# A change to a kernel

A Trainium2 kernel in raw Bass. Each change is traced through the code before it is run; then its result is given, and at the end why.

## The inputs

From the reference program:

~~~python
kernel_name = 'mk_seq_postln_d2_jaxref_r8_128fe3'
~~~

The reference program's inputs, by name, type and shape:

~~~text
L0_attn_x: float32 [16, 256, 128]
L0_attn_Wqkv: float32 [128, 384]
L0_attn_Wproj: float32 [128, 128]
L0_attn_bproj: float32 [128]
L0_attn_q_scale: float32 [8]
L0_attn_k_scale: float32 [8]
L0_ffn_gate_w: float32 [16, 128]
L0_ffn_w1: float32 [16, 128, 512]
L0_ffn_w2: float32 [16, 512, 128]
L1_attn_Wq: float32 [128, 128]
L1_attn_Wk: float32 [128, 128]
L1_attn_Wv: float32 [128, 1024]
L1_attn_Wo: float32 [1024, 128]
L1_ffn_cn_w1: float32 [128, 128]
L1_ffn_cn_b1: float32 [128]
L1_ffn_cn_w2: float32 [128, 64]
L1_ffn_cn_b2: float32 [64]
L1_ffn_cn_w3: float32 [64, 32]
L1_ffn_cn_b3: float32 [32]
L1_ffn_cn_w4: float32 [32, 1]
L1_ffn_cn_b4: float32 [1]
L1_ffn_gc_w1: float32 [128, 64]
L1_ffn_gc_b1: float32 [64]
L1_ffn_gc_w2: float32 [64, 32]
L1_ffn_gc_b2: float32 [32]
L1_ffn_gc_w3: float32 [32, 1]
L1_ffn_gc_b3: float32 [1]
L1_ffn_adaptive_range: float32 [1]
~~~

## The kernel

This version passes the check below. Parts that the changes do not touch are left out, as marked.

~~~python
from contextlib import ExitStack
import concourse.bass as bass
from concourse import mybir
FP32 = mybir.dt.float32
BF16 = mybir.dt.bfloat16
I32 = mybir.dt.int32
U32 = mybir.dt.uint32
ALU = mybir.AluOpType
ACT = mybir.ActivationFunctionType
AX = mybir.AxisListType
P = 128
B, N, C = 16, 256, 128
NB = N // P
T = B * N
H, HD = 16, 8
DV = 64
PAIRS = H // 2
QUADS = H // 4
# ... lines 19 to 28 left out
        self.eng, self.sem, self.per_batch = eng, sem, per_batch
# ... lines 30 to 39 left out
def at_least(eng, sem, value):
    if not isinstance(value, int) or value > 0:
        eng.wait_ge(sem, value)
# ... lines 43 to 45 left out
    for sem, value in waits:
# ... lines 47 to 57 left out
def real(b):
    return not isinstance(b, int) or 0 <= b < B
# ... lines 60 to 75 left out
def constants(nc, k, gate_w, q_scale, k_scale):
    with ExitStack() as ctx:
        sb = lambda name, shape, dt: ctx.enter_context(nc.sbuf_tensor(name, shape, dt))
        sem = lambda name: ctx.enter_context(nc.semaphore(name))
# ... lines 80 to 90 left out
        def _(sp):
            sp.dma_start(gate_rows[:, :], gate_w).then_inc(loaded, 16)
            sp.dma_start(k["qks"][:, :], q_scale[None, :].broadcast_to([P, HD])).then_inc(loaded, 16)
            sp.dma_start(ks[:, :], k_scale[None, :].broadcast_to([P, HD])).then_inc(loaded, 16)
        @block.gpsimd
        def _(pool):
            pool.memset(k["ident"][:, :], 0.0).then_inc(filled, 1)
# ... lines 98 to 103 left out
            pool.affine_select(out=k["ident"][:, :], in_=k["ident"][:, :], compare_op=ALU.not_equal, fill=1.0,
# ... lines 105 to 113 left out
        def _(pe):
            pe.wait_ge(loaded, 48)
            pe.wait_ge(cut, 1)
            pe.transpose(gps[:, :], gate_rows[:, :], k["ident"][0:E, 0:E]).then_inc(gate_turned, 1)
        @block.vector
        def _(dve):
# ... lines 120 to 127 left out
            s.did(dve.tensor_copy(k["ident_bf"][:, :], k["ident"][:, :]))
# ... lines 129 to 143 left out
def l0_layer(nc, k, x, Wqkv, Wproj, bproj, w1, w2, x1_d, disp_d):
    SC = 4 * N
    CHUNKS = QUADS * NB
# ... lines 147 to 152 left out
    with ExitStack() as ctx:
        sb = lambda name, shape, dt: ctx.enter_context(nc.sbuf_tensor("l0_" + name, shape, dt))
        pb = lambda name, shape, dt: ctx.enter_context(nc.psum_tensor("l0_" + name, shape, dt))
        sem = lambda name: ctx.enter_context(nc.semaphore("l0_" + name))
        two = range(2)
# ... lines 158 to 174 left out
        vpad = [sb(f"vpad{i}", [P, NB, QUADS * VQ], FP32) for i in two]
        probs = [sb(f"probs{i}", [P, SC], FP32) for i in range(RING)]
        o_sb = sb("o_sb", [P, 2 * N], FP32)
        rden = sb("rden", [P, NB * H], FP32)
# ... lines 179 to 221 left out
        NORM, SPLIT, ATT, LN, POW, GATE, RANK = 17 + 2 * NB, 2, 2, 1 + 2 * NB + NB, 2, 6, 14
        CONTEXT_AT, GATES_AT = 1, 4
        STATS = 1 + 2 * NB
        V_OUT = NB
# ... lines 226 to 270 left out
        def _(pe):
            ident, ident_bf = k["ident"], k["ident_bf"]
# ... lines 273 to 300 left out
            def step(b, hb, p):
                o = 1 - p
                for c in range(CHUNKS):
                    if c < CHUNKS - 1 and real(b):
                        scores(b, p, c + 1)
                    if c == 6 and real(b + 2):
                        pe.wait_ge(norm_step, (b + 3) * NORM)
                        for n in range(2 * NB):
                            s, j = divmod(n, NB)
                            last = pe.transpose(ps_a[0][:, n * P:(n + 1) * P], qkn[p][:, j, s * C:(s + 1) * C], ident[:, :])
                        last.then_inc(qkT_ps, 1)
                    if c == 0 and real(b + 2):
# ... lines 313 to 315 left out
                        for j in range(NB):
                            last = pe.transpose(ps_a[0][:, j * P:(j + 1) * P], xin[p][:, j, :], ident[:, :])
# ... lines 318 to 327 left out
                    if c == CONTEXT_AT and real(b - 1):
                        pe.wait_ge(o_out, b)
                        at_least(pe, rank_step, (b - 3) * RANK + 2)
                        for q in range(NB):
                            for t in range(2):
                                last = pe.transpose(ps_b[:, (2 * q + t) * P:(2 * q + t + 1) * P],
                                                    o_sb[:, t * N + q * P:t * N + (q + 1) * P], ident[:, :])
# ... lines 335 to 337 left out
                    if c == CONTEXT_AT + 1 and real(b - 1):
                        pe.wait_ge(att_step, b * ATT)
                        for j in range(NB):
                            last = pe.transpose(ps_b[:, j * P:(j + 1) * P], att[:, j * C:(j + 1) * C], ident[:, :])
# ... lines 342 to 350 left out
                    if c == GATES_AT and real(b - 2):
# ... lines 352 to 354 left out
                        for j in range(NB):
                            last = pe.transpose(ps_b[:, j * P:(j + 1) * P], x1[p][:, j, :], ident[:, :])
# ... lines 357 to 383 left out
        def _(act):
            act.dma_start(b_proj[:, :], bproj[None, :].broadcast_to([P, C])).then_inc(w_in, 16)
# ... lines 386 to 395 left out
            def step(b, hb, p):
                o = 1 - p
                for c in range(CHUNKS):
# ... lines 399 to 434 left out
                    if c == CHUNKS - 1 and real(b + 1):
# ... lines 436 to 439 left out
                        for j in range(NB):
                            dst = vpad[o][:, j, :].rearrange("p (q g w) -> p q g w", q=QUADS, w=VW)
                            act.activation(dst[:, :, 0:8:2, 0:HD],
                                           ps_a[1][:, j * C:(j + 1) * C].rearrange("p (q g w) -> p q g w", q=QUADS, w=HD),
# ... lines 444 to 446 left out
        def _(dve):
# ... lines 448 to 450 left out
            dve.tensor_copy(w_val[:, :].rearrange("p (q r w) -> p q r w", q=QUADS, r=2),
                            w_qkv[:, 2 * C:3 * C].rearrange("p (r q w) -> p q r w", q=QUADS, r=2)).then_inc(w_val_set, 1)
# ... lines 453 to 458 left out
            over = lambda a, n: a.unsqueeze(2).broadcast_to([P, a.shape[1], n])
            each = lambda a: a.unsqueeze(1).broadcast_to([P, NB, a.shape[1]])
# ... lines 461 to 513 left out
            def routes(b, hb, p):
                s = route
                slot, limit = picked[:, :, 0], picked[:, :, 1]
                s.did(dve.tensor_tensor(choices[:, :, :, :], slots[:, :, :, :],
                                        hot[:, :, :].unsqueeze(2).broadcast_to([P, NB, 2, E]), ALU.mult))
# ... lines 519 to 540 left out
            def step(b, hb, p):
                o = 1 - p
                if real(b - 1):
# ... lines 544 to 546 left out
                    s.did(dve.reciprocal(rden[:, :], ctxs[:, :, HD]))
                    s.wait()
                    at_least(dve, attT_ps, b - 1)
                    s.did(dve.tensor_tensor(att[:, :].rearrange("p (n w) -> p n w", w=HD), ctxs[:, :, 0:HD],
                                            over(rden[:, :], HD), ALU.mult))
# ... lines 552 to 565 left out
                if real(b + 2):
# ... lines 567 to 570 left out
                    for j in range(NB):
                        scale = nr_t[:, 2 * H * j:2 * H * (j + 1)].rearrange("p (s h) -> p s h", h=H // 2)
                        s.did(dve.tensor_tensor(qkn[p][:, j, :].rearrange("p (s w h) -> p s h w", s=4, h=H // 2),
                                                ps_a[j][:, 0:2 * C].rearrange("p (s h w) -> p s h w", s=4, w=HD),
                                                scale.unsqueeze(3).broadcast_to([P, 4, H // 2, HD]), ALU.mult))
                    s.wait()
                    for j in range(NB):
                        kn = qkn[p][:, j, C:2 * C].rearrange("p (r w h) -> p r w h", r=2, h=H // 2)
                        s.did(dve.tensor_tensor(kn, kn, k["qks"][:, :].unsqueeze(1).unsqueeze(3).broadcast_to([P, 2, HD, H // 2]),
# ... lines 580 to 615 left out
        def _(pool):
# ... lines 617 to 621 left out
            for i in two:
                ones = vpad[i][:, :, :].rearrange("p j (q g w) -> p (j q) g w", q=QUADS, w=VW)[:, :, 0:8:2, HD]
                pool.memset(ones, 1.0).then_inc(v_ones, 1)
            def step(b, hb, p):
                o = 1 - p
                if real(b):
# ... lines 628 to 630 left out
                    pool.tensor_tensor(xr[p][:, :, :], xr[p][:, :, :],
                                       b_proj[:, :].unsqueeze(1).broadcast_to([P, NB, C]), ALU.add).then_inc(xr_step, 1)
# ... lines 633 to 650 left out
def second_layer_weights(sb):
    C2, C4 = C // 2, C // 4
    return {
        "w_qk_in": sb("w_qk_in", [P, 2 * C], FP32), "w_v": sb("w_v", [P, H * DV], FP32),
        "w_o": sb("w_o", [P, PAIRS, C], FP32),
        "sums": sb("sums", [P, QUADS, 32], FP32),
# ... lines 657 to 664 left out
def load_second_layer(pool, k, a, cleared, loaded):
    load = lambda dst, src: pool.dma_start(dst, src).then_inc(loaded, 16)
    column, repeated = (lambda v: v.unsqueeze(1)), (lambda v: v[None, :].broadcast_to([P, 1]))
# ... lines 668 to 673 left out
    for j in range(QUADS):
        pool.memset(k["sums"][:, j, j:32:QUADS], 1.0).then_inc(cleared, 1)
# ... lines 676 to 678 left out
    for u, half in enumerate(a["L1_attn_Wo"].rearrange("(u i d) c -> u d i c", u=2, d=DV)):
        load(k["w_o"][u * DV:(u + 1) * DV, :, :], half)
# ... lines 681 to 698 left out
    pool.wait_ge(cleared, 3 + QUADS)
def experts(nc, k, a, disp_d, eout_d):
    TILES = [(t, min(P, CAP - t)) for t in range(0, CAP, P)]
    FULL = CAP // P
    with ExitStack() as ctx:
        sb = lambda name, shape, dt: ctx.enter_context(nc.sbuf_tensor("ex_" + name, shape, dt))
        pb = lambda name, shape, dt: ctx.enter_context(nc.psum_tensor("ex_" + name, shape, dt))
        sem = lambda name: ctx.enter_context(nc.semaphore("ex_" + name))
        two = range(2)
# ... lines 708 to 721 left out
        real = lambda e: not isinstance(e, int) or 0 <= e < E
# ... lines 723 to 751 left out
        def _(pe):
            def step(e, he, q):
# ... lines 754 to 766 left out
                if real(e + 2):
                    pe.wait_ge(xe_in[p], (half(2) + 1) * LOADS)
                    at_least(pe, xeT_sb, e + 2)
                    for t, n in TILES:
                        last = pe.transpose(ps_x[:, t:t + n], xe[p][0:n, t // P, :], k["ident"][0:n, 0:n])
# ... lines 772 to 814 left out
def second_layer(nc, k, rden_d, x1_d, eout_d, out):
    PRE = 8
    CYCLES, HALVES, GROUPS, GB = 3, 2, 4, 4
    RUNS = CYCLES * HALVES
    W = GB * P
    HB = GROUPS * GB
# ... lines 821 to 824 left out
    with ExitStack() as ctx:
        sb = lambda name, shape, dt: ctx.enter_context(nc.sbuf_tensor("l1_" + name, shape, dt))
        pb = lambda name, shape, dt: ctx.enter_context(nc.psum_tensor("l1_" + name, shape, dt))
        sem = lambda name: ctx.enter_context(nc.semaphore("l1_" + name))
        two = range(2)
# ... lines 830 to 843 left out
        rest = sb("rest", [P, 2 * N], FP32)
        q_ring, k_ring = k["q_ring"], k["k_ring"]
        all_values = sb("values", [P, 2, NB, H * DV], FP32)
        values = [all_values[:, i, :, :] for i in two]
        neg_max = sb("neg_max", [P, 3, 2, 2, 4], BF16)
        max_rows = [sb(f"max_rows{i}", [8, N], BF16) for i in two]
        all_probs = sb("probs", [P, P_RING, 2, 2 * N], FP32)
        probs = [all_probs[:, i, :, :] for i in range(P_RING)]
        ctxs = [sb(f"ctx{i}", [P, PAIRS, N], FP32) for i in two]
        rden = sb("rden", [P, N], FP32)
        rrep = sb("rrep", [P, 2, QUADS, N], FP32)
        y3 = sb("y3", [P, NB, C], FP32)
        by_key = pb("by_key", [P, 2, 512], FP32)
        by_query = pb("by_query", [P, 2, 512], FP32)
        ps_c = pb("ps_c", [P, 2, N], FP32)
        ps_v = pb("ps_v", [P, 512], FP32)
        ps_d = pb("ps_d", [P, 512], FP32)
        ps_m = pb("ps_m", [P, 512], FP32)
        w_turned = sem("w_turned")
        index_set, fetched, xa_in = sem("index_set"), [sem(f"fetched{i}") for i in two], [sem(f"xa_in{i}") for i in two]
        x2_step, pow2, pow3, x3_step = (sem(n) for n in ("x2_step", "pow2", "pow3", "x3_step"))
        xT_ps, xT_sb, qk_ps, hi_sb, split_step, lo_sb = (sem(n) for n in ("xT_ps", "xT_sb", "qk_ps", "hi_sb", "split_step", "lo_sb"))
        stacks_in = [sem(f"stacks_in{i}") for i in range(RINGS)]
        v_ps, v_sb = sem("v_ps"), sem("v_sb")
        query_ps, max_done, combined, rows_ps, rows_sb = (sem(n) for n in ("query_ps", "max_done", "combined", "rows_ps", "rows_sb"))
        rows_in = [sem(f"rows_in{i}") for i in two]
        key_ps, p_sb, masked, ctx_ps, ctx_sb, sum_ps = (sem(n) for n in ("key_ps", "p_sb", "masked", "ctx_ps", "ctx_sb", "sum_ps"))
        rden_sb, rden_out, rrep_in, divided, wo_ps = (sem(n) for n in ("rden_sb", "rden_out", "rrep_in", "divided", "wo_ps"))
        x3 = k["x3"]
        cur = k["w_both"][:, :, :, :].rearrange("p i k (b c) -> p (i k b) c", c=C)
        twisted = all_probs[:, :, :, :].rearrange("p i u (b c) -> p (i u b) c", c=C)
        result = all_values[:, :, :, :].rearrange("p i j (b c) -> p (i j b) c", c=C)
# ... lines 876 to 881 stand in the diff
        h2 = [sb(f"h2_{i}", [P, W], FP32) for i in two]
        h3 = sb("h3", [P, W], FP32)
        tanh_t = sb("tanh_t", [P, HB], FP32)
        coupling = sb("coupling", [P, CYCLES, ALL], FP32)
        product = sb("product", [P, HB], FP32)
        context_sum = sb("context_sum", [P, HALVES, BATCHES], FP32)
        gh1, gh2 = sb("gh1", [F2, BATCHES], FP32), sb("gh2", [F3, BATCHES], FP32)
        tanh_g = sb("tanh_g", [P, BATCHES], FP32)
        base = sb("base", [P, HALVES, BATCHES], FP32)
        crossed = sb("crossed", [P, 2, ALL], FP32)
        straight = sb("straight", [P, 2, ALL], FP32)
        both, squares = sb("both", [P, 2, HB], FP32), sb("squares", [P, 2, HB], FP32)
        moments = sb("moments", [P, 2, ALL], FP32)
        mean_t, mean_sq = sb("mean_t", [P, ALL], FP32), sb("mean_sq", [P, ALL], FP32)
        var, rstd = sb("var", [P, HB], FP32), sb("rstd", [P, HB], FP32)
        factors, shift = sb("factors", [P, 2, ALL], FP32), sb("shift", [P, ALL], FP32)
        ps_t = [by_query[:, i, :] for i in two]
        ps_1 = [ps_m[:, :], by_key[:, 0, :]]
        ps_2 = [by_key[:, 1, :], ps_c[:, :, :].rearrange("p e n -> p (e n)")]
        ps_3, ps_z = ps_d[:, :], ps_d[:, 0:HB]
        ps_g = [ps_d[:, 0:BATCHES], ps_v[:, 0:BATCHES]]
        t_ps, x3T_sb, h1_ps, h1_sb = (sem(n) for n in ("t_ps", "x3T_sb", "h1_ps", "h1_sb"))
        h2_ps, h2_sb, h3_ps, h3_sb, z_ps, tanh_sb = (sem(n) for n in ("h2_ps", "h2_sb", "h3_ps", "h3_sb", "z_ps", "tanh_sb"))
        setup, summed, g_ps, g_sb, base_set = (sem(n) for n in ("setup", "summed", "g_ps", "g_sb", "base_set"))
        twisted_set, moment_step, couple_step = (sem(n) for n in ("twisted_set", "moment_step", "couple_step"))
# ... lines 907 to 912 stand in the diff
        ACT_BLOCKS = 3
        block = ctx.enter_context(nc.Block())
        turned = ps_m[0:8, :].bitcast(BF16)[:, 0:N]
        X2, X3, SPLIT, POW, V_OUT = 4 * NB, 1 + 3 * NB, 2, 2, 2 * NB
        ring_full = lambda b: (b // RINGS + 1) * 16 * SLOT_LOADS
        def rows(dram, b):
            return dram[b * N:(b + 1) * N, :].rearrange("(j p) c -> p j c", p=P)
        def steps(step):
            for b in range(-4, B + 2):
                step(b)
        @block.sync
        def _(sp):
            def rows_to_stack(b, half):
                sp.wait_ge(rows_sb, b * 2 + half + 1)
                for u in two:
                    row = 64 * u + 63
# ... lines 929 to 935 stand in the diff
                    at_least(sp, divided, (b - 1) * QUADS)
                    src = rden_d[b % 2].rearrange("(u e r) n -> u e r n", u=2, e=2)
                    for u in two:
                        sp.dma_start(rrep[u * DV:(u + 1) * DV, :, :, :],
                                     src[u, :, 0:QUADS, :].unsqueeze(0).broadcast_to([DV, 2, QUADS, N])).then_inc(rrep_in, 16)
                if real(b + 4):
                    at_least(sp, x2_step, (b + 2) * X2 + NB)
                    sp.dma_start(xa[b % 2][:, :, :], rows(x1_d, b + 4)).then_inc(xa_in[b % 2], 16)
                if real(b + 2):
                    i = (b + 2) % RINGS
                    at_least(sp, key_ps, (b + 3 - RINGS) * PRE)
                    sp.wait_ge(hi_sb, b + 3)
                    load_slots(sp, 0, parts[b % 2], q_ring[i], k_ring[i], stacks_in[i])
                    sp.wait_ge(split_step, (b + 3) * SPLIT)
                    load_slots(sp, 1, parts[b % 2], q_ring[i], k_ring[i], stacks_in[i])
                    sp.wait_ge(lo_sb, b + 3)
                    load_slots(sp, 2, parts[b % 2], q_ring[i], k_ring[i], stacks_in[i])
                if real(b + 1):
                    rows_to_stack(b + 1, 0)
                    rows_to_stack(b + 1, 1)
            steps(step)
            for g in range(HALVES * GROUPS):
                sp.wait_ge(normed[g], 1)
                sp.dma_start(out[g * W:(g + 1) * W, :].rearrange("(j p) c -> p j c", p=P),
                             result[:, g * GB:(g + 1) * GB, :]).then_inc(stored, 16)
            sp.wait_ge(stored, 16 * HALVES * GROUPS)
        @block.tensor
        def _(pe):
            ident, ident_bf = k["ident"], k["ident_bf"]
            pe.wait_ge(w_turned, 1)
            def x_by_channel(b):
                if real(b):
                    pe.wait_ge(x2_step, (b + 1) * X2)
                    at_least(pe, rows_sb, b * 2 - 2)
                    for j in range(NB):
                        last = pe.transpose(ps_m[:, j * P:(j + 1) * P], x2[b % X2_RING][:, j, :], ident[:, :])
# ... lines 972 to 979 left out
            def values_of(b, n):
                if real(b):
                    j, half = divmod(n, 2)
                    if n == 0:
                        at_least(pe, x3_step, (b - 3) * X3 + 1)
# ... lines 985 to 988 left out
            def scores_by_query(b, c):
                if real(b):
# ... lines 991 to 994 left out
                    for u in two:
                        r = slice(64 * u, 64 * u + 64)
                        pe.matmul(by_query[0:64, u, P:3 * P], ident_bf[r, r], k["corner"][r, :],
                                  start=True, stop=False, skip_group_check=True)
                    for u in two:
                        r = slice(64 - 64 * u, 128 - 64 * u)
                        later = by_query[64:128, u, P:3 * P].rearrange("p (a k) -> p a k", k=P)[:, :, 64:P]
                        pe.matmul(later, ident_bf[r, r], k["corner"][r, :].rearrange("p (a k) -> p a k", k=P)[:, :, 0:64],
                                  start=True, stop=False, skip_group_check=True)
                    for u in two:
                        r = slice(64 * u, 64 * u + 63)
                        pe.matmul(by_query[:, u, 0:2 * P], q_ring[i][r, c, P:N], k_ring[i][r, c, :],
                                  start=False, stop=False, skip_group_check=True)
                    for u in two:
                        r = slice(64 * u, 64 * u + 63)
                        last = pe.matmul(by_query[:, u, 2 * P:3 * P], q_ring[i][r, c, 0:P], k_ring[i][r, c, 0:P],
# ... lines 1011 to 1038 left out
                                         start=True, stop=True)
                    last.then_inc(key_ps, 1)
            def context(b, c):
                if real(b):
                    if c == 0:
                        pe.wait_ge(v_sb, (b + 1) * V_OUT)
                    if c % 2 == 0:
                        at_least(pe, ctx_sb, b * QUADS + c // 2)
                    pe.wait_ge(masked, b * PRE + c + 1)
                    pr = probs[c % P_RING]
                    for kb, first, q0 in ((0, 0, 0), (1, N, P)):
                        for u in two:
                            h = PRE * u + c
                            last = pe.matmul(ps_c[u * DV:(u + 1) * DV, c % 2, q0:N],
                                             values[b % 2][:, kb, h * DV:(h + 1) * DV],
                                             pr[:, u, first:first + N - q0], start=kb == 0, stop=kb == 1)
                    if c % 2:
                        last.then_inc(ctx_ps, 1)
            def denominators(b, j):
                if real(b):
                    if j == 0:
                        at_least(pe, rden_sb, b)
                    for kb, first, q0 in ((0, 0, 0), (1, N, P)):
                        for g in range(4):
                            u, e = divmod(g, 2)
                            last = pe.matmul(ps_d[32 * g:32 * g + 32, q0:N], sums[:, j, :],
                                             probs[(2 * j + e) % P_RING][:, u, first:first + N - q0],
                                             start=j == 0 and kb == 0, stop=j == QUADS - 1 and kb == 1)
                    last.then_inc(sum_ps, 1)
            def project(b, j):
                if real(b):
                    if j == 0:
# ... lines 1071 to 1076 stand in the diff
                        last = pe.matmul(ps_v[:, j * C:(j + 1) * C], ctxs[b % 2][:, i, j * P:(j + 1) * P], w_o[:, i, :],
                                         start=i == 0, stop=i == PAIRS - 1)
                    if j == NB - 1:
                        last.then_inc(wo_ps, 1)
            def step(b):
                x_by_channel(b + 2)
                scores_by_key(b, 2)
                context(b, 0)
                scores_by_query(b + 1, 1)
                scores_by_key(b, 3)
                context(b, 1)
                denominators(b, 0)
                queries_keys(b + 2)
                scores_by_query(b + 1, 2)
                scores_by_key(b, 4)
                context(b, 2)
                values_of(b + 1, 0)
                scores_by_query(b + 1, 3)
                scores_by_key(b, 5)
                context(b, 3)
                denominators(b, 1)
                values_of(b + 1, 1)
                scores_by_query(b + 1, 4)
                scores_by_key(b, 6)
                context(b, 4)
                maxima_by_head(b + 1, 0)
                values_of(b + 1, 2)
                scores_by_query(b + 1, 5)
                scores_by_key(b, 7)
                context(b, 5)
                denominators(b, 2)
                values_of(b + 1, 3)
                scores_by_query(b + 1, 6)
                scores_by_key(b + 1, 0)
                context(b, 6)
                project(b - 1, 0)
                scores_by_query(b + 1, 7)
                scores_by_key(b + 1, 1)
                context(b, 7)
                denominators(b, 3)
# ... lines 1117 to 1127 stand in the diff
                at_least(pe, x3T_sb, n * GROUPS + g - 1)
                for j in range(GB):
                    last = pe.transpose(ps_t[g % 2][:, j * P:(j + 1) * P], src[:, s * HB + g * GB + j, :], ident[:, :])
                last.then_inc(t_ps, 1)
            def layer1(n, g):
                pe.wait_ge(x3T_sb, n * GROUPS + g + 1)
                if n == 0 and g == 0:
                    pe.wait_ge(rows_sb, B * 2)
                elif n == 0 and g == 1:
                    pe.wait_ge(p_sb, B * PRE)
                at_least(pe, h1_sb, n * GROUPS + g - 1)
                pe.matmul(ps_1[g % 2], w1[:, :], x3T[g][:, :], start=True, stop=True).then_inc(h1_ps, 1)
            def layer2(n, i):
                pe.wait_ge(h1_sb, n * GROUPS + 2 * i + 2)
                if n == 0 and i == 1:
                    pe.wait_ge(ctx_sb, B * QUADS)
                at_least(pe, h2_sb, (n - 1) * 2 + i + 1)
                for u in two:
                    last = pe.matmul(ps_2[i][u * F2:(u + 1) * F2, :], w2[:, :], h1[2 * i + u][:, :], start=True, stop=True)
                last.then_inc(h2_ps, 1)
            def layer3(n):
                pe.wait_ge(h2_sb, n * 2 + 2)
                if n == 0:
                    pe.wait_ge(g_sb, G)
                at_least(pe, tanh_sb, n)
                for i in two:
                    last = pe.matmul(ps_3[i * F2:(i + 1) * F2, :], w3[:, :], h2[i][:, :], start=True, stop=True)
                last.then_inc(h3_ps, 1)
            def layer4(n):
                pe.wait_ge(h3_sb, n + 1)
                for j in range(GB):
                    last = pe.matmul(ps_z[:, j:HB:GB], h3[:, j * P:(j + 1) * P], w4[:, :], start=True, stop=True)
                last.then_inc(z_ps, 1)
            def global_layer(s, i):
                if i == 0:
                    pe.wait_ge(summed, (s + 1) * GROUPS)
                    if s == 0:
                        pe.wait_ge(setup, SETUP)
                        pe.wait_ge(rden_sb, B)
                    pe.matmul(ps_g[s][0:F2, :], g1[:, :], context_sum[:, s, :], start=True, stop=True).then_inc(g_ps, 1)
                else:
                    pe.wait_ge(g_sb, s * G + i)
                    if i == 1:
                        pe.matmul(ps_g[s][0:F3, :], g2[:, :], gh1[:, :], start=True, stop=True).then_inc(g_ps, 1)
                    else:
                        pe.matmul(ps_g[s], g3_rep[:, :], gh2[:, :], start=True, stop=True).then_inc(g_ps, 1)
            def last_step():
                b = B - 1
                scores_by_key(b, 2)
                context(b, 0)
                scores_by_key(b, 3)
                context(b, 1)
                denominators(b, 0)
                turn(0, 0)
                scores_by_key(b, 4)
                context(b, 2)
                scores_by_key(b, 5)
                context(b, 3)
                denominators(b, 1)
                turn(0, 1)
                scores_by_key(b, 6)
                context(b, 4)
                layer1(0, 0)
                scores_by_key(b, 7)
                context(b, 5)
                denominators(b, 2)
                turn(0, 2)
                context(b, 6)
                turn(0, 3)
                context(b, 7)
                denominators(b, 3)
# ... lines 1199 to 1206 stand in the diff
                project(B - 2, 1)
                global_layer(0, 2)
            def second_run():
                layer2(0, 1)
# ... lines 1211 to 1224 stand in the diff
                layer2(n - 1, 1)
                turn(n, 0)
                if n == HALVES:
                    global_layer(1, 0)
                turn(n, 1)
                layer3(n - 1)
                if n == HALVES:
                    global_layer(1, 1)
                layer1(n, 0)
                turn(n, 2)
                if n == HALVES:
                    global_layer(1, 2)
                layer4(n - 1)
                layer1(n, 1)
                turn(n, 3)
                layer1(n, 2)
                layer2(n, 0)
                layer1(n, 3)
            for b in range(-4, B - 1):
                step(b)
            last_step()
            first_run()
            second_run()
            for n in range(HALVES, RUNS):
                run(n)
            layer2(RUNS - 1, 1)
            layer3(RUNS - 1)
            layer4(RUNS - 1)
        @block.scalar
        def _(act):
            def exponential(b, c):
                if real(b):
                    act.wait_ge(key_ps, b * PRE + c + 1)
                    at_least(act, sum_ps, b * QUADS + c // 2 - P_RING // 2 + 1)
# ... lines 1259 to 1270 left out
            def values_out(b, n):
                if real(b):
                    j, half = divmod(n, 2)
                    act.wait_ge(v_ps, b * V_OUT + n + 1)
                    if n == 0:
                        at_least(act, ctx_ps, (b - 1) * QUADS)
                    act.activation(values[b % 2][:, j, half * 512:(half + 1) * 512], ps_v[:, :], ACT.Copy).then_inc(v_sb, 1)
            def context_out(b, j):
                if real(b):
                    act.wait_ge(ctx_ps, b * QUADS + j + 1)
# ... lines 1281 to 1308 left out
            def gelu1(n, g):
                act.wait_ge(h1_ps, n * GROUPS + g + 1)
# ... lines 1311 to 1333 left out
            def copy_out(n, g):
                act.wait_ge(t_ps, n * GROUPS + g + 1)
                at_least(act, h1_ps, (n - 1) * GROUPS + g + 1)
                if 0 < n <= HALVES:
                    act.wait_ge(summed, (n - 1) * GROUPS + g + 1)
                act.activation(x3T[g][:, :], ps_t[g % 2], ACT.Copy).then_inc(x3T_sb, 1)
# ... lines 1340 to 1412 left out
            for g in range(ACT_LATE, GROUPS):
                scale_last(0, g, range(GB))
            for g in range(GROUPS):
# ... lines 1416 to 1418 left out
        def _(dve):
            dve.tensor_copy(w_qk[:, :].rearrange("p (s r c h) -> p (s r) c h", s=2, r=2, h=8),
                            w_qk_in[:, :].rearrange("p (s r h c) -> p (s r) c h", s=2, r=2, c=HD)).then_inc(w_turned, 1)
            added, layer3, split = Steps(dve, x2_step, X2), Steps(dve, x3_step, X3), Steps(dve, split_step, SPLIT)
# ... lines 1423 to 1447 left out
                if real(b):
                    at_least(dve, xT_ps, b - X2_RING + 1)
                    normalise(added, y2, mv2[:, :, :], rstd2[:, :], pow2, b, x2[b % X2_RING])
            def add_attention(b):
                if real(b):
                    s = layer3.batch(b)
                    at_least(dve, x3_step, b * X3)
                    dve.wait_ge(wo_ps, b + 1)
                    s.did(dve.tensor_tensor(y3[:, :, :], ps_v[:, 0:N].rearrange("p (j c) -> p j c", j=NB),
                                            x2[b % X2_RING][:, :, :], ALU.add))
                    statistics(s, y3, stats3, mv3(b), pow3, b)
            def third_input(b):
                if real(b):
                    normalise(layer3, y3, mv3(b), rstd3(b), pow3, b, k["x3"][:, b * NB:(b + 1) * NB, :])
            def maxima(b, c):
                if real(b):
                    half, h = divmod(c, 4)
                    dve.wait_ge(query_ps, b * PRE + c + 1)
                    if h == 0:
                        at_least(dve, rows_ps, (b - 1) * 2 + half + 1)
                    dve.tensor_reduce(neg_max[:, :, half, :, h].rearrange("p a u -> p u a"),
                                      by_query[:, :, 0:3 * P].rearrange("p u (a q) -> p u a q", a=3),
                                      AX.X, ALU.max, negate=True).then_inc(max_done, 1)
                    if h == 3:
                        dve.wait_ge(max_done, b * PRE + c + 1)
                        dve.tensor_tensor(neg_max[:, 0, half, :, :], neg_max[:, 0, half, :, :], neg_max[:, 1, half, :, :],
                                          ALU.min).then_inc(combined, 1)
            def reciprocals(b):
                if real(b):
                    dve.wait_ge(sum_ps, (b + 1) * QUADS)
                    at_least(dve, rden_out, b * 16)
                    dve.reciprocal(rden[:, :], ps_d[:, 0:N]).then_inc(rden_sb, 1)
# ... lines 1480 to 1488 stand in the diff
                    dve.wait_ge(hi_sb, b + 1)
                    at_least(dve, lo_sb, b)
                    s.did(dve.tensor_tensor(rest[:, :], ps_m[:, :], parts[b % 2][:, 0, :], ALU.subtract))
                    s.wait()
                    s.did(dve.tensor_copy(parts[b % 2][:, 1, :], rest[:, :]))
                    s.end()
            def step(b):
                reciprocals(b - 1)
                add_attention(b - 2)
                maxima(b + 1, 1)
                add_expert(b + 3)
                maxima(b + 1, 2)
                third_input(b - 2)
                lower_parts(b + 2)
                maxima(b + 1, 3)
                second_input(b + 3)
                maxima(b + 1, 4)
                divide(b - 1, 0)
                divide(b - 1, 1)
                maxima(b + 1, 5)
                divide(b - 1, 2)
                divide(b - 1, 3)
                maxima(b + 1, 6)
                maxima(b + 1, 7)
                maxima(b + 2, 0)
            moment = Steps(dve, moment_step, GROUPS + 3)
            def of_half(s):
                return slice(s * HB, (s + 1) * HB)
            def set_up():
                dve.tensor_copy(g3_rep[:, :], g3[:, :].broadcast_to([F3, P])).then_inc(setup, 1)
                dve.tensor_scalar(b4[:, :], b4[:, :], 0.5, None, ALU.mult).then_inc(setup, 1)
                dve.tensor_scalar(gb3[:, :], gb3[:, :], 0.5, None, ALU.mult).then_inc(setup, 1)
# ... lines 1521 to 1526 stand in the diff
                dve.tensor_tensor(moments[:, 0, :], mean_sq[:, :], k["mv3"][:, :, 1], ALU.mult).then_inc(setup, 1)
                dve.wait_ge(setup, SETUP + MOMENTS)
            def token_sums(s, g):
                dve.wait_ge(x3T_sb, s * GROUPS + g + 1)
                dve.tensor_reduce(context_sum[:, s, 2 * g:2 * g + 2], x3T[g][:, :].rearrange("p (b n) -> p b n", n=N),
                                  AX.X, ALU.add).then_inc(summed, 1)
            def global_part(s):
                dve.wait_ge(g_sb, (s + 1) * G)
                dve.tensor_scalar(base[:, s, :], tanh_g[:, :], spread_g[:, :], 0.1, ALU.mult, ALU.add).then_inc(base_set, 1)
            def twisted_moments(s):
                m = moment.batch(s)
                for g in range(GROUPS):
                    blocks = slice(s * HB + g * GB, s * HB + (g + 1) * GB)
                    m.did(dve.tensor_reduce(mean_t[:, blocks], twisted[:, blocks, :], AX.X, ALU.add))
                m.wait()
                m.did(dve.tensor_scalar(mean_t[:, of_half(s)], mean_t[:, of_half(s)], 1.0 / C, None, ALU.mult))
                m.wait()
                m.did(dve.tensor_tensor(mean_sq[:, of_half(s)], mean_t[:, of_half(s)], mean_t[:, of_half(s)], ALU.mult))
                m.wait()
                m.did(dve.tensor_tensor(moments[:, 1, of_half(s)], moments[:, 0, of_half(s)], mean_sq[:, of_half(s)], ALU.subtract))
                m.end()
            def couple(n):
                s, cycle = n % HALVES, n // HALVES
                if cycle == 0:
                    dve.wait_ge(base_set, n + 1)
                dve.wait_ge(tanh_sb, n + 1)
                dve.scalar_tensor_tensor(coupling[:, cycle, of_half(s)].rearrange("p (b j) -> p b j", j=NB),
                                         tanh_t[:, :].rearrange("p (b j) -> p b j", j=NB), spread_t[:, :],
                                         base[:, s, :].unsqueeze(2).broadcast_to([P, BATCHES, NB]),
                                         ALU.mult, ALU.add).then_inc(couple_step, 1)
                dve.wait_ge(couple_step, n + 1)
            def move_first(n, g):
                dve.wait_ge(twisted_set, n * GROUPS + g + 1)
# ... lines 1560 to 1564 left out
            def move_second(n):
# ... lines 1566 to 1573 left out
                for g in range(GROUPS):
                    dve.wait_ge(scaled, s * GROUPS + g + 1)
# ... lines 1576 to 1583 left out
            def variances(s):
                half = of_half(s)
                f = Steps(dve, var_step, VAR).batch(s)
                twice = lambda a: a.unsqueeze(1).broadcast_to([P, 2, HB])
# ... lines 1588 to 1596 left out
                f.end()
            def last_factors(s, part, roots, steps):
                blocks, here = slice(s * HB + part.start, s * HB + part.stop), part
                n = part.stop - part.start
                dve.wait_ge(root_set, roots)
                dve.tensor_tensor(factors[:, :, blocks], both[:, :, here],
                                  rstd[:, here].unsqueeze(1).broadcast_to([P, 2, n]), ALU.mult).then_inc(factor_step, 1)
                dve.wait_ge(factor_step, steps + 1)
                dve.scalar_tensor_tensor(shift[:, blocks], factors[:, 1, blocks], -1.0, mean_t[:, blocks], ALU.mult, ALU.mult)\
                   .then_inc(factor_step, 1)
            def last_move(s, g):
                if s == 0:
                    if g < ACT_LATE:
                        dve.wait_ge(by_pool, g + 1)
                    else:
                        dve.wait_ge(by_act, g - ACT_LATE + 1)
                else:
                    dve.wait_ge(by_act, GROUPS - ACT_LATE + g + 1)
                    dve.wait_ge(by_pool, ACT_LATE + g + 1)
                for j in range(GB):
                    t = s * HB + g * GB + j
                    last = dve.scalar_tensor_tensor(result[:, t, :], twisted[:, t, :], factors[:, 1, t:t + 1], result[:, t, :],
                                                    ALU.mult, ALU.add)
                last.then_inc(normed[s * GROUPS + g], 1)
            def last_step():
                reciprocals(B - 2)
                add_attention(B - 3)
                third_input(B - 3)
                set_up()
                for g in range(GROUPS):
                    token_sums(0, g)
                reciprocals(B - 1)
# ... lines 1629 to 1648 stand in the diff
                global_part(1)
# ... lines 1650 to 1655 stand in the diff
            first_runs()
            for n in (2, 3):
                couple(n)
                move_second(n)
                twisted_moments(n % HALVES)
            couple(4)
            variances(0)
            last_factors(0, slice(0, HB), 1, 0)
            for g in range(ACT_LATE):
                last_move(0, g)
            couple(5)
            variances(1)
            for g in range(ACT_LATE, GROUPS):
                last_move(0, g)
            for g in range(GROUPS):
                last_factors(1, slice(g * GB, (g + 1) * GB), 2 + g, 2 + 2 * g)
                if g > 0:
                    last_move(1, g - 1)
            last_move(1, GROUPS - 1)
        @block.gpsimd
        def _(pool):
            def root(pow_sem, step_sem, done, mv, veps, rstd, b):
                if real(b):
                    pool.wait_ge(step_sem, done)
                    pool.tensor_scalar(veps[:, :], mv[:, :, 1], EPS_LN, None, ALU.add).then_inc(pow_sem, 1)
                    pool.wait_ge(pow_sem, b * POW + 1)
                    pool.tensor_tensor(rstd, veps[:, :], k["minus_half"][:, 0:NB], ALU.pow).then_inc(pow_sem, 1)
            def mask(b, c):
                if real(b):
                    pool.wait_ge(p_sb, b * PRE + c + 1)
                    corners = probs[c % P_RING][:, :, :].rearrange("p u (a q) -> p (u a) q", q=N)[:, :, 0:P]
                    pool.affine_select(out=corners, in_=corners, compare_op=ALU.is_ge, fill=0.0, base=0,
# ... lines 1688 to 1702 left out
            def step(b):
                mask(b, 2)
                root(pow3, x3_step, (b - 2) * X3 + 1 + 2 * NB, mv3(b - 2), veps3, rstd3(b - 2), b - 2)
# ... lines 1706 to 1715 left out
            def twist(group):
                blocks = slice(group * GB, (group + 1) * GB)
                x, to = (t[:, blocks, :].rearrange("p b (q w) -> p b q w", w=Q) for t in (x3, twisted))
                if group == 0:
                    pool.wait_ge(sum_ps, B * QUADS)
                pool.wait_ge(x3_step, 2 * (group + 1) * X3)
                pool.tensor_copy(to[:, :, 0:4:3, :], x[:, :, 2:0:-1, :])
                pool.tensor_scalar(to[:, :, 1:3, :], x[:, :, 3::-3, :], -1.0, None, ALU.mult).then_inc(twisted_set, 1)
            def scale_second(s, g):
                blocks = slice(s * HB + g * GB, s * HB + (g + 1) * GB)
                pool.wait_ge(alpha_set, s * 4 + 3)
                pool.tensor_tensor(cur[:, blocks, :], x3[:, blocks, :],
                                   crossed[:, 1, blocks].unsqueeze(2).broadcast_to([P, GB, C]), ALU.mult).then_inc(scaled, 1)
            def last_root(s, part):
                pool.wait_ge(var_step, (s + 1) * VAR)
                pool.tensor_tensor(rstd[:, part], var[:, part],
                                   k["minus_half"][:, 0:1].broadcast_to([P, part.stop - part.start]), ALU.pow).then_inc(root_set, 1)
# ... lines 1733 to 1741 left out
            for group in range(HALVES * GROUPS - 1):
                twist(group)
            root(pow3, x3_step, (B - 2) * X3 + 1 + 2 * NB, mv3(B - 2), veps3, rstd3(B - 2), B - 2)
            root(pow3, x3_step, (B - 1) * X3 + 1 + 2 * NB, mv3(B - 1), veps3, rstd3(B - 1), B - 1)
            twist(HALVES * GROUPS - 1)
            for s in two:
                for g in range(GROUPS):
# ... lines 1749 to 1752 left out
            for g in range(GROUPS):
# ... lines 1754 to 1756 left out
            scale_last(1, GROUPS - 1, range(ACT_BLOCKS, GB))
def program(nc, a, out, debug=None):
# ... lines 1759 to 1764 left out
    with ExitStack() as ctx:
        sb = lambda name, shape, dt: ctx.enter_context(nc.sbuf_tensor(name, shape, dt))
        k = {
            "ident": sb("ident", [P, P], FP32), "ident_bf": sb("ident_bf", [P, P], BF16),
# ... lines 1769 to 1813 left out
~~~

## The check

Each version is built for the chip and then run in the instruction-level simulator with its race detector on. The run must end, and the outputs must be finite and agree with the reference within bounds. A version can fail by a data race, a semaphore race, a deadlock, NaN or inf, wrong values, a read of memory that it has not written, or a refusal by the build. The simulator fills memory that was never written with NaN and refuses most reads of bytes that still belong to an earlier tile.

## Change 1, to the kernel above

~~~diff
--- before.py
+++ after.py
@@ -876,6 +876,7 @@
         (w1, w2, w3, w4), (b1, b2, b3, b4) = k["cn_w"], k["cn_b"]
         (g1, g2, g3), (gb1, gb2, gb3), spread = k["gc_w"], k["gc_b"], k["spread"]
         g3_rep = sb("g3_rep", [F3, P], FP32)
+        of_pair = sb("of_pair", [P, QUADS, 2, P], FP32)
         spread_g, spread_t = sb("spread_g", [P, 1], FP32), sb("spread_t", [P, 1], FP32)
         x3T = [sb(f"x3T{i}", [P, W], FP32) for i in range(GROUPS)]
         h1 = [sb(f"h1_{i}", [P, W], FP32) for i in range(GROUPS)]
@@ -907,6 +908,7 @@
         alpha_set, scaled, moved = (sem(n) for n in ("alpha_set", "scaled", "moved"))
         var_step, root_set, factor_step = sem("var_step"), sem("root_set"), sem("factor_step")
         by_act, by_pool = sem("by_act"), sem("by_pool")
+        of_pair_set, spread_ps = sem("of_pair_set"), sem("spread_ps")
         normed, stored = [sem(f"normed{i}") for i in range(HALVES * GROUPS)], sem("stored")
         SETUP, MOMENTS, G, VAR = 5, 2, 3, 5
         ACT_LATE = 2
@@ -929,7 +931,7 @@
                     sp.dma_start(q_ring[b % RINGS][row:row + 1, 4 * half:4 * half + 4, :],
                                  max_rows[half][4 * u:4 * u + 4, :]).then_inc(rows_in[half], 16)
             def step(b):
-                if real(b - 1):
+                if real(b - 1) and b < B:
                     sp.wait_ge(rden_sb, b)
                     sp.dma_start(rden_d[b % 2], rden[:, :]).then_inc(rden_out, 16)
                     sp.wait_ge(rden_out, b * 16)
@@ -1071,6 +1073,8 @@
                         pe.wait_ge(v_sb, min(b + 3, B) * V_OUT)
                         if b < B - 1:
                             pe.wait_ge(divided, (b + 1) * QUADS)
+                        else:
+                            pe.wait_ge(x3_step, (B - 2) * X3 + 1)
                     for i in range(PAIRS):
                         if j == 0 and b == B - 1 and i % 2 == 0:
                             pe.wait_ge(divided, b * QUADS + i // 2 + 1)
@@ -1117,11 +1121,21 @@
                 project(b - 1, 1)
                 maxima_by_head(b + 1, 1)
                 scores_by_query(b + 2, 0)
+            def spread_reciprocals(j):
+                if j == 0:
+                    pe.wait_ge(of_pair_set, QUADS * 2)
+                    pe.wait_ge(rden_sb, B)
+                    pe.wait_ge(x3T_sb, GROUPS)
+                at_least(pe, divided, (B - 1) * QUADS + j - 1)
+                for e in two:
+                    last = pe.matmul(by_query[:, j % 2, e * N:(e + 1) * N], of_pair[:, j, e, :], rden[:, :], start=True, stop=True)
+                last.then_inc(spread_ps, 1)
             def turn(n, g):
                 src, s = (x3 if n < HALVES else cur), n % HALVES
                 if n == 0:
                     pe.wait_ge(max_done, B * PRE)
                 elif n == 1:
+                    pe.wait_ge(divided, B * QUADS)
                     pe.wait_ge(x3_step, (B // 2 + 2 * g + 2) * X3)
                 else:
                     pe.wait_ge(moved, (n - 2) * GROUPS + g + 1)
@@ -1199,8 +1213,12 @@
             def first_run():
                 layer1(0, 1)
                 layer1(0, 2)
+                spread_reciprocals(0)
+                spread_reciprocals(1)
                 layer2(0, 0)
                 layer1(0, 3)
+                spread_reciprocals(2)
+                spread_reciprocals(3)
                 global_layer(0, 0)
                 project(B - 2, 0)
                 global_layer(0, 1)
@@ -1211,14 +1229,14 @@
                 turn(1, 0)
                 turn(1, 1)
                 layer3(0)
+                project(B - 1, 0)
+                project(B - 1, 1)
                 layer1(1, 0)
                 turn(1, 2)
                 layer4(0)
                 layer1(1, 1)
                 layer1(1, 2)
                 layer2(1, 0)
-                project(B - 1, 0)
-                project(B - 1, 1)
                 turn(1, 3)
                 layer1(1, 3)
             def run(n):
@@ -1480,9 +1498,14 @@
             def divide(b, j):
                 if real(b):
                     dve.wait_ge(ctx_sb, b * QUADS + j + 1)
-                    dve.wait_ge(rrep_in, (b + 1) * 32)
+                    if b < B - 1:
+                        dve.wait_ge(rrep_in, (b + 1) * 32)
+                        spread_out = rrep[:, :, j, :]
+                    else:
+                        dve.wait_ge(spread_ps, j + 1)
+                        spread_out = by_query[:, j % 2, :].rearrange("p (e n) -> p e n", e=2)
                     dve.tensor_tensor(ctxs[b % 2][:, 2 * j:2 * j + 2, :], ctxs[b % 2][:, 2 * j:2 * j + 2, :],
-                                      rrep[:, :, j, :], ALU.mult).then_inc(divided, 1)
+                                      spread_out, ALU.mult).then_inc(divided, 1)
             def lower_parts(b):
                 if real(b):
                     s = split.batch(b)
@@ -1521,6 +1544,11 @@
                 dve.tensor_scalar(spread_g[:, :], spread[:, :], 0.7, None, ALU.mult).then_inc(setup, 1)
                 dve.tensor_scalar(spread_t[:, :], spread[:, :], 0.3, None, ALU.mult).then_inc(setup, 1)
                 dve.wait_ge(setup, SETUP)
+            def pick_rows():
+                for j in range(QUADS):
+                    for e in two:
+                        dve.tensor_copy(of_pair[:, j, e, :].rearrange("p (u d) -> p u d", u=2),
+                                        k["ident"][:, 32 * e + j:P:64].unsqueeze(2).broadcast_to([P, 2, DV])).then_inc(of_pair_set, 1)
             def mean_squares():
                 dve.tensor_tensor(mean_sq[:, :], k["rstd3"][:, :], k["rstd3"][:, :], ALU.mult).then_inc(setup, 1)
                 dve.wait_ge(setup, SETUP + 1)
@@ -1629,20 +1657,20 @@
                 for j in range(QUADS):
                     divide(B - 2, j)
             def first_runs():
+                for j in range(QUADS):
+                    divide(B - 1, j)
                 add_attention(B - 2)
                 third_input(B - 2)
                 global_part(0)
                 token_sums(1, 0)
                 token_sums(1, 1)
+                add_attention(B - 1)
                 couple(0)
+                third_input(B - 1)
                 move_first(0, 0)
-                for j in range(QUADS):
-                    divide(B - 1, j)
                 move_first(0, 1)
                 token_sums(1, 2)
-                add_attention(B - 1)
                 move_first(0, 2)
-                third_input(B - 1)
                 move_first(0, 3)
                 mean_squares()
                 token_sums(1, 3)
@@ -1650,6 +1678,7 @@
                 couple(1)
                 for g in range(GROUPS):
                     move_first(1, g)
+            pick_rows()
             for b in range(-4, B - 1):
                 step(b)
             last_step()
~~~

### Trace

1. The hunks, in order:
 - SBUF `of_pair` [128,4,2,128] fp32, 4096 bytes per partition.
 - Semaphores `of_pair_set` and `spread_ps`.
 - SP `step`: the rden/rrep DMA round trip is skipped at b=16.
 - `project`: b=15 waits `x3_step`.
 - New `spread_reciprocals(j)` writes `by_query[:, j % 2]`. `turn(1,g)` waits `divided`.
 - `first_run` places the four spreads.
 - `second_run` moves both halves of `project(B - 1)` up.
 - `divide` for b=15 reads `by_query` instead of `rrep`.
 - `pick_rows` fills `of_pair` on VectorE.
 - `first_runs` is reordered: `divide(B - 1)` goes first, with `add_attention(B - 1)` and `third_input(B - 1)` earlier. `pick_rows()` runs before the steps.

2. Does the selection give the same numbers as `rrep`? The denominators write rows 32g..32g+31 with g=2u+e. `sums[:, j, j:32:QUADS]` puts pair j's sum on rows 32g+j, 32g+j+4 and so on, and all 128 rows are filled over j=0..3. The old DMA viewed this as (u e r) and took r=j, which is row 64u+32e+j. The new `k["ident"][:, 32 * e + j:P:64]` takes columns 32e+j and 32e+j+64. For j=0,e=0 these are 0 and 64; for j=3,e=1 they are 35 and 99. Each is repeated over 64 d. As lhsT [K=128,M=128], output row 64u+d equals rden row 64u+32e+j. Same row, same e and n layout, so the values match.

3. Shapes and engines. Each matmul has N=256 fp32 and fills half of one 2 KiB bank. The e=1 matmul with `start=True` clears bits, not data, as the Trainium skill's PSUM page states, so the e=0 half survives. `divide` takes one PSUM input and one SBUF input, both [128,2,256], which is legal for VectorE. `pick_rows` is an SBUF copy of shape [128,2,64].

4. Who writes `of_pair` and `rden` before PE reads them? Eight copies each increment `of_pair_set`, and PE waits for QUADS*2=8. `ident` was built in the constants phase, and `ident_bf` is already copied from it there. `rden` for b=15 is written by `reciprocals(15)`, which raises `rden_sb` to 16=B, and PE waits for that. That reciprocal waits `rden_out` for 240; SP step 15 is the last to issue, after `rden_sb` 15, and reaches 15*16=240. The removed step 16 would have made 256, which no printed line still needs. `rrep_in` reaches 15*32=480, exactly what `divide(14)` asks. Closed.

5. Are the `by_query` banks free? Before spread 0 the banks hold `turn(0,0..3)`, read by `copy_out` on ScalarE. The wait `x3T_sb` for GROUPS=4 covers all four reads; `max_done` in `turn(0)` covered the maxima. Spread 0 writes bank 0 (`divided` 59) and spread 1 writes bank 1 (60). Spread 2 rewrites bank 0 at 60+1=61, after `divide(15,0)`. Spread 3 rewrites bank 1 at 62, after `divide(15,1)`. VectorE reading bank 1 while PE writes bank 0 is two different banks. Afterwards `turn(1,g)` waits for 64, so all four reads are over. `turn(2,g)` comes later on the same PE queue.

6. Can PE hang in `spread_reciprocals(2)`? It needs `divide(15,0)`, hence `ctx_sb` 61 and `spread_ps` 1. Spread 3 needs `ctx_sb` 62. `context(15,6)` in `last_step` already waited for `ctx_sb` 60+3=63, so ScalarE has passed those copies whatever its hidden order. VectorE reaches `divide(15,0)` after `token_sums(0,0..3)`, `reciprocals(15)` and `divide(14,j)`. These need x3T_sb 4, sum_ps 64 and rrep_in 480, all produced without spread 2. `layer1(0,3)` waiting on h1_sb 2 is independent of `divide`.

7. `divide(15,3)` needs `ctx_sb` 64, and VectorE now stops there earlier. Could ScalarE's last context copy depend on a later VectorE item? PE's `layer2(0,1)` waits `ctx_sb` 64 at the start of `second_run`, before `turn(1,0)`, so that copy must precede any `copy_out(1,*)`. What can precede it are gelus for n=0 and the global part. Their PE sources need `summed` 4, `setup` 5, `rden_sb` 16, `divided` 60 and 62, all reached without `divide(15,3)`. No cycle.

8. The moved projection. PE order is layer2(0,1), turn(1,0), turn(1,1), layer3(0), project(15,0), project(15,1). The new wait is (16-2)*X3+1 = 14*X3+1. `add_attention(14)`'s first `did` reads `ps_v` and brings that count, so the overwrite of `ps_v` is ordered. That `add_attention` needs `wo_ps` 15 from `project(14,1)` in `first_run`. `turn(1,0)` and `turn(1,1)` need x3_step 10*X3 and 12*X3, already present after batch 13. The old position had no such explicit wait; the new line supplies it.

9. VectorE onward. `third_input(14)` needs the Pool root for 14, which stands after `twist(6)`. `twist(6)` needs 14*X3, from `third_input(13)`. `global_part(0)` needs `g_sb` 3. `token_sums(1,0)` and `token_sums(1,1)` need x3T_sb 5 and 6, from turns before the projection. Even if ScalarE puts a gelu for `layer1(1,0)` first, PE gets there, since project(15) needs only `add_attention(14)`, `divided` 64 and `v_sb` 64, for which `project(14,0)` already waited. `add_attention(15)` then finds `wo_ps` 16. `couple(0)` needs `layer4(0)`, which precedes `turn(1,3)`. `third_input(15)` follows and releases `turn(1,3)` at (8+6+2)*X3=16*X3. The Pool root for 15 precedes `twist(7)`, so it does not wait on `third_input(15)`.

10. Shared buffers after the reorder. `y3` is rewritten by `add_attention(15)` after `at_least(dve, x3_step, 15*X3)`, so `third_input(14)` has finished reading. `couple(0)` between the two uses neither `y3` nor the `layer3` object. `ps_v` is next written by `global_layer(1,0)`, after `summed` 8. `token_sums(1,3)` comes after `add_attention(15)`, whose read is complete.

11. Space: 4 KiB more per partition. The printed l1 buffers do not give the total, because ring sizes and k entries are left out, so it cannot be formed. Two more semaphores is small growth. Nothing printed shows either limit crossed.

12. Forecast: no fault found. The riskiest new access is spread 2 overwriting bank 0 of `by_query` while VectorE may be dividing. `at_least(pe, divided, (B - 1) * QUADS + j - 1)` closes it at 61, and the `x3T_sb` and `divided` 64 waits close the two ends. The residual risk is SBUF space.

Verdict before the run: it passes the check (chance of passing: 86 in 100).

### Result

The version passed the check.

## Why change 1 passed

A near version failed with a data race:

~~~text
PsumBankConflict: PSUM bank conflict (core 0): PE WRITE(l1_ps_v) and the earlier DVE READ(l1_ps_v) both use PSUM bank 5, partitions 0-31, and nothing orders them: the earlier instruction is DVE instruction #1417 and engine PE is only synchronized with DVE instructions through #1416.
Prior Instruction I-12748 : DVE TensorTensor wait:S[l1_wo_ps]>=15 out=[dt.float32@l1_y3_set:[[256, 128], [1, 256]]] in=[dt.float32@l1_ps_v_set:[[512, 128], [1, 256]], dt.float32@l1_x2_6_set:[[256, 128], [1, 256]]] op=AluOpType.add  update:S[l1_x3_step]++1
[cut]
~~~

From that version to this one:

~~~diff
--- before.py
+++ after.py
@@ -1074,4 +1074,6 @@
                         if b < B - 1:
                             pe.wait_ge(divided, (b + 1) * QUADS)
+                        else:
+                            pe.wait_ge(x3_step, (B - 2) * X3 + 1)
                     for i in range(PAIRS):
                         if j == 0 and b == B - 1 and i % 2 == 0:
~~~

The likeliest place to break was bank 5, `ps_v`. `project(B - 1, 0)` overwrites it while `add_attention(B - 2)` may still be reading the output of `project(B - 2, ...)`. Before the change VectorE issued `add_attention(B - 2)` ahead of `divide(B - 1, j)`. The wait on `divided` for 61 inside `project(B - 1, 0)` therefore covered the read as well.

The change puts the four divides first. Even `divided` at 64, which `turn(1, g)` waits for, now says nothing about the read that follows them.

The added wait restores the order. `(B - 2) * X3 + 1` is 14*7+1 = 99, the count that the reading tensor_tensor itself posts.

The near version lacks only that `else` branch. Its message names a PE write of `l1_ps_v` against the DVE read that waits for `l1_wo_ps` >= 15, which is `add_attention(14)`. It says PE is synchronized only through #1416 while the reader is #1417. From the printed order #1416 is likely `divide(15, 3)`.

The deciding rule, from the message, is that a PE write and a DVE read of one bank and the same partitions must be ordered. The Trainium skill's PSUM page has the same rule by bank and quadrant. A hardware run of either version: not run.

The trace in hindsight. The forecast was right. Step 8 decided it: it took the wait at 14*X3+1 to the first `did` of `add_attention(14)`, the read that the near version's message names. It left unsaid that the wait on `divided` gave the same protection before the reorder, and step 12 ranked the `by_query` reuse as riskier. Recounted: `divided` thresholds 59 to 62, then 64; `rden_out` 240; `rrep_in` 480; `x3_step` 99. Step 7 rests partly on ScalarE's order, which is left out, and step 11 could form no space total; the pass settles both for the build and the simulator.

To carry over. When consumer work is reordered on one engine, check each wait on a later instruction's semaphore that also protected an earlier read of a reused PSUM bank: once the read moves behind that instruction, the producer needs a wait that covers the read, such as one on the read's own increment or on that of a later compute instruction of the reading engine.
